# Layer-norm apply moved from the Pool engine to the Vector engine in the attention steps and the expert slot loop, with the slot's waits and index copies reordered

A Trainium2 kernel in raw Bass, reviewed for correctness before it was run.

## The reference

~~~python
import numpy as np
import jax
import jax.numpy as jnp
def _softmax(x, axis=-1):
    return jax.nn.softmax(x, axis=axis)
def _gelu(x):
    return jax.nn.gelu(x, approximate=True)
def _silu(x):
    return jax.nn.silu(x)
def _sigmoid(x):
    return jax.nn.sigmoid(x)
def _layernorm(x, axis=-1, eps=1e-05):
    m = jnp.mean(x, axis=axis, keepdims=True)
    v = jnp.var(x, axis=axis, keepdims=True)
    return (x - m) / jnp.sqrt(v + eps)
def _scatter_add(tgt, idx, src, axis=0):
    return tgt.at[idx].add(src)
def _segment_sum(src, seg, n):
    return jax.ops.segment_sum(src, seg, n)
kernel_name = 'mk_decoder_postln_d1_seqx_r4_242853'
def setup_inputs(seed: int=0):
    np.random.seed(seed)
    _w = jnp.asarray
    def _rec_inputs():
        import jax
        import jax.numpy as jnp
        _rk = jax.random.key(seed)
        x = 0.0002417 + 0.9998 * jax.random.normal(jax.random.fold_in(_rk, 1), (8, 112, 256), jnp.float32)
        _lenS = 112 - jax.random.randint(jax.random.fold_in(_rk, 7), (8,), 0, max(1, 112 // 4) + 1, jnp.int32)
        _lenS2 = 375 - jax.random.randint(jax.random.fold_in(_rk, 8), (8,), 0, max(1, 375 // 4) + 1, jnp.int32)
        _ctx_1024P = jax.random.normal(jax.random.fold_in(_rk, 11), (8, 16, 256), jnp.float32)
        _ctx_1024c = jax.random.dirichlet(jax.random.fold_in(_rk, 511), 0.3 * jnp.ones((16,), jnp.float32), (8, 375))
        _ctx_1024t = jnp.einsum('bsk,bkd->bsd', _ctx_1024c, _ctx_1024P)
        _ctx_1024t = _ctx_1024t * jax.lax.rsqrt(jnp.mean(jnp.square(_ctx_1024t)) + 1e-12) * 0.953939
        ctx_1024 = 7.22013e-05 + 1.00017 * (_ctx_1024t + 0.3 * jax.random.normal(jax.random.fold_in(_rk, 611), (8, 375, 256), jnp.float32))
        return (x, ctx_1024)
    x, ctx_1024 = _rec_inputs()
    def _L0_attn_setup():
        import jax, jax.numpy as jnp
        import numpy as np
        B, S, D = (4, 512, 256)
        SCALE = 1.0 / np.sqrt(D)
        key = jax.random.key(seed)
        k1, k2, k3 = jax.random.split(key, 3)
        x = jax.random.normal(k1, (B, S, D), dtype=jnp.float32)
        bound = 1.0 / np.sqrt(D)
        W_qk = jax.random.uniform(k2, (D, D), minval=-bound, maxval=bound, dtype=jnp.float32)
        W_v = jax.random.uniform(k3, (D, D), minval=-bound, maxval=bound, dtype=jnp.float32)
        alibi_slope = jnp.full((1,), 0.5, dtype=jnp.float32)
        return {'x': x, 'W_qk': W_qk, 'W_v': W_v, 'alibi_slope': alibi_slope}
    _L0_attn_all = _L0_attn_setup()
    _L0_attn_in = {k: v for k, v in _L0_attn_all.items() if k in ('W_qk', 'W_v', 'alibi_slope')}
    del _L0_attn_all
    def _L0_xattn_setup():
        import jax, jax.numpy as jnp
        import numpy as np
        D_MODEL = 256
        B, S = (4, 512)
        key = jax.random.key(seed)
        ks = jax.random.split(key, 10)
        s = 1.0 / np.sqrt(D_MODEL)
        return {'k': jax.random.normal(ks[0], (B, S, D_MODEL), jnp.float32), 'v': jax.random.normal(ks[1], (B, S, D_MODEL), jnp.float32), 'q': jax.random.normal(ks[2], (B, S, D_MODEL), jnp.float32), 'Wk': jax.random.normal(ks[3], (D_MODEL, D_MODEL), jnp.float32) * s, 'Wv': jax.random.normal(ks[4], (D_MODEL, D_MODEL), jnp.float32) * s, 'bv': jnp.zeros((D_MODEL,), jnp.float32), 'Wq': jax.random.normal(ks[5], (D_MODEL, D_MODEL), jnp.float32) * s, 'bq': jnp.zeros((D_MODEL,), jnp.float32), 'Wo': jax.random.normal(ks[6], (D_MODEL, D_MODEL), jnp.float32) * s, 'bo': jnp.zeros((D_MODEL,), jnp.float32)}
    _L0_xattn_all = _L0_xattn_setup()
    _L0_xattn_in = {k: v for k, v in _L0_xattn_all.items() if k in ('Wk', 'Wv', 'bv', 'Wq', 'bq', 'Wo', 'bo')}
    del _L0_xattn_all
    def _L0_ffn_setup():
        import jax, jax.numpy as jnp
        import numpy as np
        D_MODEL = 256
        D_FF = 1024
        NUM_EXPERTS = 8
        key = jax.random.key(seed)
        ks = jax.random.split(key, 8)
        scale_in = 1.0 / np.sqrt(D_MODEL)
        scale_ff = 1.0 / np.sqrt(D_FF)
        x = jax.random.normal(ks[0], (4, 512, D_MODEL), dtype=jnp.float32)
        gate_w = jax.random.uniform(ks[1], (NUM_EXPERTS, D_MODEL), jnp.float32, -scale_in, scale_in)
        gate_b = jax.random.uniform(ks[2], (NUM_EXPERTS,), jnp.float32, -scale_in, scale_in)
        expert_bias = jnp.zeros((NUM_EXPERTS,), dtype=jnp.float32)
        w1 = jax.random.uniform(ks[3], (NUM_EXPERTS, D_MODEL, D_FF), jnp.float32, -scale_in, scale_in)
        b1 = jax.random.uniform(ks[4], (NUM_EXPERTS, D_FF), jnp.float32, -scale_in, scale_in)
        w2 = jax.random.uniform(ks[5], (NUM_EXPERTS, D_FF, D_MODEL), jnp.float32, -scale_ff, scale_ff)
        b2 = jax.random.uniform(ks[6], (NUM_EXPERTS, D_MODEL), jnp.float32, -scale_ff, scale_ff)
        return {'x': x, 'gate_w': gate_w, 'gate_b': gate_b, 'expert_bias': expert_bias, 'w1': w1, 'b1': b1, 'w2': w2, 'b2': b2}
    _L0_ffn_all = _L0_ffn_setup()
    _L0_ffn_in = {k: v for k, v in _L0_ffn_all.items() if k in ('gate_w', 'gate_b', 'expert_bias', 'w1', 'b1', 'w2', 'b2')}
    del _L0_ffn_all
    return {'x': x, 'ctx_1024': ctx_1024, 'L0_attn_W_qk': _L0_attn_in['W_qk'], 'L0_attn_W_v': _L0_attn_in['W_v'], 'L0_attn_alibi_slope': _L0_attn_in['alibi_slope'], 'L0_xattn_Wk': _L0_xattn_in['Wk'], 'L0_xattn_Wv': _L0_xattn_in['Wv'], 'L0_xattn_bv': _L0_xattn_in['bv'], 'L0_xattn_Wq': _L0_xattn_in['Wq'], 'L0_xattn_bq': _L0_xattn_in['bq'], 'L0_xattn_Wo': _L0_xattn_in['Wo'], 'L0_xattn_bo': _L0_xattn_in['bo'], 'L0_ffn_gate_w': _L0_ffn_in['gate_w'], 'L0_ffn_gate_b': _L0_ffn_in['gate_b'], 'L0_ffn_expert_bias': _L0_ffn_in['expert_bias'], 'L0_ffn_w1': _L0_ffn_in['w1'], 'L0_ffn_b1': _L0_ffn_in['b1'], 'L0_ffn_w2': _L0_ffn_in['w2'], 'L0_ffn_b2': _L0_ffn_in['b2']}
def reference(x, ctx_1024, L0_attn_W_qk, L0_attn_W_v, L0_attn_alibi_slope, L0_xattn_Wk, L0_xattn_Wv, L0_xattn_bv, L0_xattn_Wq, L0_xattn_bq, L0_xattn_Wo, L0_xattn_bo, L0_ffn_gate_w, L0_ffn_gate_b, L0_ffn_expert_bias, L0_ffn_w1, L0_ffn_b1, L0_ffn_w2, L0_ffn_b2):
    import jax
    import jax.numpy as jnp
    def _L0_attn_ref(x, W_qk, W_v, alibi_slope):
        import jax, jax.numpy as jnp
        import numpy as np
        B, S, D = (4, 512, 256)
        SCALE = 1.0 / np.sqrt(D)
        seq_len = x.shape[1]
        scores = jnp.einsum('bqe,bke->bqk', x @ W_qk, x) * SCALE
        kpos = jnp.arange(seq_len, dtype=x.dtype)[None, :]
        qpos = jnp.arange(seq_len, dtype=x.dtype)[:, None]
        scores = scores + (kpos - qpos) * alibi_slope[0]
        causal = qpos >= kpos
        scores = jnp.where(causal, scores, -jnp.inf)
        attn = jax.nn.softmax(scores, axis=-1)
        v = x @ W_v.T
        return jnp.einsum('bqk,bkd->bqd', attn, v)
    def _L0_xattn_ref(k, v, q, Wk, Wv, bv, Wq, bq, Wo, bo):
        import jax, jax.numpy as jnp
        import numpy as np
        D_MODEL = 256
        B, S = (4, 512)
        kp = jnp.einsum('bsd,ed->bse', k, Wk)
        vp = jnp.einsum('bsd,ed->bse', v, Wv) + bv
        qp = jnp.einsum('bsd,ed->bse', q, Wq) + bq
        scale = 1.0 / jnp.sqrt(jnp.float32(kp.shape[-1]))
        scores = jnp.einsum('bqd,bkd->bqk', qp, kp) * scale
        probs = jax.nn.softmax(scores, axis=-1)
        ctx = jnp.einsum('bqk,bkd->bqd', probs, vp)
        return jnp.einsum('bqd,ed->bqe', ctx, Wo) + bo
    def _L0_ffn_ref(x, gate_w, gate_b, expert_bias, w1, b1, w2, b2):
        import jax, jax.numpy as jnp
        import numpy as np
        D_MODEL = 256
        D_FF = 1024
        NUM_EXPERTS = 8
        gate_logits = jnp.einsum('bsd,ed->bse', x, gate_w) + gate_b + expert_bias
        top_idx = jnp.argmax(gate_logits, axis=-1)
        out = jnp.zeros_like(x)
        for e in range(NUM_EXPERTS):
            mask = (top_idx == e)[..., None].astype(x.dtype)
            h = jax.nn.relu(jnp.einsum('bsd,df->bsf', x, w1[e]) + b1[e])
            y = jnp.einsum('bsf,fd->bsd', h, w2[e]) + b2[e]
            out = out + mask * y
        return out
    x = _layernorm(x + _L0_attn_ref(x, L0_attn_W_qk, L0_attn_W_v, L0_attn_alibi_slope), axis=-1)
    x = _layernorm(x + _L0_xattn_ref(ctx_1024, ctx_1024, x, L0_xattn_Wk, L0_xattn_Wv, L0_xattn_bv, L0_xattn_Wq, L0_xattn_bq, L0_xattn_Wo, L0_xattn_bo), axis=-1)
    x = _layernorm(x + _L0_ffn_ref(x, L0_ffn_gate_w, L0_ffn_gate_b, L0_ffn_expert_bias, L0_ffn_w1, L0_ffn_b1, L0_ffn_w2, L0_ffn_b2), axis=-1)
    return x
_drawn_inputs = setup_inputs
def setup_inputs(seed=0):
    import zlib
    import numpy as np
    out = dict(_drawn_inputs(seed))
    spreads = {'L0_xattn_bv': (0.0, 0.1),
     'L0_xattn_bq': (0.0, 0.1),
     'L0_xattn_bo': (0.0, 0.1),
     'L0_ffn_expert_bias': (0.0, 0.1)}
    factors = {'L0_ffn_b1': 3.987, 'L0_ffn_b2': 3.167}
    for name, (base, spread) in spreads.items():
        noise = np.random.default_rng([zlib.crc32(name.encode()), seed]).standard_normal(out[name].shape)
        drawn = base * np.exp(spread * noise) if base else spread * noise
        out[name] = jnp.asarray(drawn.astype(out[name].dtype))
    for name, factor in factors.items():
        out[name] = (out[name] * factor).astype(out[name].dtype)
    return out
~~~

## The kernel before

This version passed the check below.

Parts that the change does not touch are left out, as marked.

~~~python
from contextlib import ExitStack
import concourse.bass as bass
from concourse import mybir
F32 = mybir.dt.float32
BF16 = mybir.dt.bfloat16
F16 = mybir.dt.float16
I32 = mybir.dt.int32
U32 = mybir.dt.uint32
ALU = mybir.AluOpType
ACT = mybir.ActivationFunctionType
AX = mybir.AxisListType
P = 128
MASKED = -1.0e30
EPS = 1e-5
DROP = 4096
def decoder_layer(nc, x, ctx_in, w_qk, w_v, slope, wk, w_xv, bv, wq, bq, wo, bo,
                  gate_w, gate_b, expert_bias, w1, b1, w2, b2, out):
    B, S, D = x.shape
    SK = ctx_in.shape[1]
    E, _, F = w1.shape
    DC = D // P
    KC = 3
    SP_ = SK // KC
    FC = F // P
    N = B * S
    TILES = -(-N // P)
    SLOTS = TILES + E - 1
    COLS = SLOTS + 2
    WE = 2 * DC * F
    QW = WE // 4
    QF = F // 4
    SCALE = float(D) ** -0.5
    assert S <= P and SP_ * KC == SK and SP_ <= P and DC == 2 and FC * D == DC * F
    with ExitStack() as stack:
        def sb(name, shape, dt=F32):
            return stack.enter_context(nc.sbuf_tensor(name, shape, dt))
        def sem(name):
            return stack.enter_context(nc.semaphore(name))
        x2_rows = nc.dram_tensor("x2_rows", [N, D], F32, kind="Internal").ap()
        b2_parts = nc.dram_tensor("b2_parts", [3, E, D], BF16, kind="Internal").ap()
# ... lines 41 to 83 left out
        class Room:
            def __init__(self):
                self.at = 0
            def take(self, rows, *shape, dt=F32):
                n = 1
                for d in shape:
                    n *= d
                words = n if dt == F32 else n // 2
                v = work[0:rows, self.at:self.at + words]
                self.at += words
                assert self.at <= work.shape[1]
# ... lines 95 to 98 left out
                if len(shape) == 3:
                    v = v.rearrange("p (a b c) -> p a b c", b=shape[1], c=shape[2])
                return v
        own = sb("cw_own", [SP_, KC, D])
        room = Room()
        cw = [own[:, :, :], room.take(SP_, KC, D)]
        x_all = room.take(S, B, D)
        xT = room.take(P, DC, S)
        gT = room.take(P, DC, S)
        uT = room.take(P, DC, S)
        x1T = room.take(P, DC, S)
        rT = room.take(P, DC, S)
        cT = room.take(P, DC, SK)
        pc = room.take(S, SK)
        pcT = room.take(SP_, KC, S)
        ccT = room.take(P, DC, S)
        y2 = room.take(S, D)
        st = sb("st", [P, 64])
        logit = sb("logit", [S, B, E])
        oh16 = sb("oh16", [S, B, E], BF16)
        low16 = sb("low16", [S, P], BF16)
        ones16 = sb("ones16", [S, P], BF16)
        row_in = sb("row_in", [P, COLS], I32)
        row_out = sb("row_out", [P, COLS], I32)
        slot_expert = sb("slot_expert", [1, COLS], I32)
        slots_used = sb("slots_used", [1, 2], I32)
        idx_in = [sb(f"idx_in{u}", [P, 1], I32) for u in range(2)]
        idx_out = [sb(f"idx_out{u}", [P, 1], I32) for u in range(2)]
        room = Room()
        place16 = room.take(S, B, P, dt=F16)
        slot16 = room.take(S, B, 2, COLS, dt=F16)
        hid = room.take(P, F)
        hid_hi = room.take(P, FC, P, dt=F16)
        hid_lo = room.take(P, FC, P, dt=BF16)
        xg = [room.take(P, D) for u in range(2)]
        xgT_hi = room.take(P, DC, P, dt=F16)
        xgT_lo = room.take(P, DC, P, dt=BF16)
        y3 = room.take(P, D)
        y3n = [room.take(P, D) for u in range(2)]
        x_keep = room.take(P, D)
        bank = [stack.enter_context(nc.psum_tensor(f"bank{n}", [P, 512], F32)) for n in range(8)]
        def cols2(b, n=S):
            return bank[b][:, 0:DC * n].rearrange("p (c n) -> p c n", c=DC)
        names = """x0_in x_in xw_ready ctx_in0 ctx_in1 wqk_in wv_in
            slope_in a_in m_in gate_in b1_in b2_raw_in ident_ready ones_ready
            alibi_flat alibi_ready wide_ready tables_ready
            wvT_psum wvT_ready woT_psum woT_ready gwT_psum gwT_ready a_psum a_ready m_psum m_ready c_psum
            c_ready bx_psum bx_ready b1_ready b2_split b2_stored b2_in b2_zeroed
            stage_in0 stage_in1 stage_in2 stage_in3 hi_ready0 hi_ready1 hi_ready2 hi_ready3
            lo_ready0 lo_ready1 lo_ready2 lo_ready3
            xT_psum xT_ready gT_psum gT_ready sc_psum sc_biased sc_max p_ready p_inv pT_psum pT_ready
            uT_psum uT_ready out1_psum y1_ready y1_bn y1_agg y1_eps y1_rstd x1_ready x1b_ready
            x1T_psum x1T_ready rT_psum rT_ready cT_psum cT_ready sc2_psum sc2_max pc_ready pc_inv
            pcT_psum pcT_ready ccT_psum ccT_ready out2_psum y2_ready y2_bn y2_agg y2_eps y2_rstd x2_ready x2_stored
            x2T_psum x2T_ready gate_psum logit_ready
            route route2 hot_ready rank_psum table16_ready table_psum used_ready
            idx_ready0 idx_ready1 oidx_ready0 oidx_ready1 gathered0 gathered1 kept xgT_psum xgT_hi_ready xgT_lo_ready
            h0_psum h1_psum h2_psum h3_psum h0_ready h1_ready h2_ready h3_ready
            hi0_ready hi1_ready hi2_ready hi3_ready lo0_ready lo1_ready lo2_ready lo3_ready y3_psum y3_ready y3_bn y3_agg y3_eps y3_rstd o_ready
            scattered0 scattered1 passed""".split()
        s = {n: sem(n) for n in names}
        c_in = [s["ctx_in0"], s["ctx_in1"]]
        gathered = [s["gathered0"], s["gathered1"]]
        scattered = [s["scattered0"], s["scattered1"]]
        idx_ready = [s["idx_ready0"], s["idx_ready1"]]
        oidx_ready = [s["oidx_ready0"], s["oidx_ready1"]]
        def waited(e):
            e.sem_inc(s["passed"], 1)
        class Step:
# ... lines 168 to 171 left out
            def batch(self, k):
                n = self.n - k
                return n if not isinstance(n, int) or 0 <= n < B else None
            def half(self, k):
                side = (self.u - k) % 2
                return side, self.t + (self.u - k - side) // 2
        STAGES = 5
        FIRST = 4
        assert FIRST + E == B + STAGES - 1
        def part(w, e, q):
            return w[:, bass.ds(e * WE + q * QW, QW)]
        def staged(q):
            return stage[:, q * QW:(q + 1) * QW]
        def has_expert(p):
            return not isinstance(p.n, int) or p.n >= FIRST
        FULL = -(-(STAGES - 1) // 2)
        def run_steps(e, step, between=None):
# ... lines 189 to 199 left out
        def _(sp):
            def load_ctx(k, step):
# ... lines 202 to 204 left out
                sp.dma_start(cw[side].rearrange("p c d -> p (c d)") if side else cw[side][:, :, :].rearrange("p c d -> p (c d)"),
                             ctx_in[bass.ds(step.n - k, 1), :, :].rearrange("o (p c) d -> (o p) (c d)", c=KC)).then_inc(c_in[side], 16)
            def load_expert(e):
                if isinstance(e, int) and e == 0:
                    sp.wait_ge(s["bx_psum"], 1)
                    sp.wait_ge(s["m_psum"], 1)
                for q in range(4):
                    if not (isinstance(e, int) and e == 0):
                        sp.wait_ge(s[f"lo_ready{q}"], e)
                        sp.wait_ge(s[f"hi_ready{q}"], e)
                    if q < 2:
                        src = w1[bass.ds(e, 1), q * P:(q + 1) * P, :].rearrange("o p f -> p (o f)")
                        sp.dma_start(stage[:, q * QW:(q + 1) * QW], src).then_inc(s[f"stage_in{q}"], 16)
                    else:
                        h = q - 2
                        src = w2[bass.ds(e, 1), h * F // 2:(h + 1) * F // 2, :].rearrange("o (c p) d -> p (o c) d", p=P)
                        sp.dma_start(stage[:, q * QW:(q + 1) * QW].rearrange("p (c d) -> p c d", d=D), src).then_inc(s[f"stage_in{q}"], 16)
            def load(name, dst, src):
                sp.dma_start(dst, src, allow_slow_non_contiguous=True).then_inc(s[name], 16)
            def load_weight(name, dst, src):
                load(name, dst, src.rearrange("(c p) e -> p c e", p=P))
            def step(p):
                if p.g is not None:
                    sp.wait_ge(s["x2_ready"], p.g + 1)
                    sp.dma_start(x2_rows[bass.ds(p.g * S, S), :], x2[:, :]).then_inc(s["x2_stored"], 16)
                if p.batch(1) is not None and not (isinstance(p.n, int) and p.n < 3):
                    load_ctx(1, p)
                if not (isinstance(p.n, int) and p.n in (FIRST - 1 + E, *range(FIRST - 1))):
                    load_expert(p.n - FIRST + 1)
            sp.sem_inc(s["x2_stored"], 16)
            load("x0_in", x_all[:, 0, :], x[0])
            load_weight("wqk_in", wqk_s[:, :, :], w_qk)
# ... lines 237 to 242 left out
            load_ctx(0, Step(0, 0))
            load_weight("m_in", raw_wo, wo)
            load_weight("m_in", raw_xv, w_xv)
            load("m_in", bv_col[:, :], bv.rearrange("(c p) -> p c", p=P))
            load("m_in", bo_row[:, :], bo.rearrange("(o d) -> o d", o=1))
            load_ctx(0, Step(0, 1))
            load("gate_in", gw_raw[:, :], gate_w)
            load("gate_in", gb_raw[:, 0, :], gate_b.partition_broadcast(S))
            load("gate_in", gb_raw[:, 1, :], expert_bias.partition_broadcast(S))
            load("b1_in", b1_raw[:, :], b1.rearrange("e (c p) -> (e c) p", p=P))
            load("b2_raw_in", b2_raw[:, :], b2)
            run_steps(sp, step)
        @block.gpsimd
        def _(pool):
            pool.memset(ident[:, :], 0.0).then_inc(s["ident_ready"], 1)
            pool.wait_ge(s["ident_ready"], 1)
            pool.affine_select(out=ident[:, :], in_=ident[:, :], compare_op=ALU.not_equal, fill=1.0, base=0,
                               pattern=[[-1, P]], channel_multiplier=1).then_inc(s["ident_ready"], 1)
            def normalize(n, dst, y, rows, k):
                mean, var = st[0:rows, 8 * n + 1:8 * n + 2], st[0:rows, 8 * n + 2:8 * n + 3]
                pool.wait_ge(s[f"y{n}_agg"], k + 1)
                pool.tensor_tensor(var, var, st[0:rows, 40:41], ALU.add).then_inc(s[f"y{n}_eps"], 1)
                pool.wait_ge(s[f"y{n}_eps"], k + 1)
                pool.tensor_tensor(var, var, st[0:rows, 41:42], ALU.pow).then_inc(s[f"y{n}_rstd"], 1)
                pool.wait_ge(s[f"y{n}_rstd"], k + 1)
                waited(pool)
                return pool.tensor_scalar(dst, y, mean, var, ALU.subtract, ALU.mult)
            def split_lo(p, q):
                e = p.n - FIRST
                pool.wait_ge(s[f"hi_ready{q}"], e + 1)
                pool.wait_ge(s[f"stage_in{q}"], 16 * (e + 1))
                pool.tensor_tensor(part(w_lo, e, q), staged(q), part(w_hi, e, q), ALU.subtract).then_inc(s[f"lo_ready{q}"], 1)
            def add_bias(p):
                side, before = p.half(2)
                pool.wait_ge(s["x1_ready"], p.c + 1)
                if not (isinstance(before, int) and before == 0):
                    pool.wait_ge(s["y2_ready"], p.c - 1)
                pool.wait_ge(s["bx_ready"], 1)
                pool.tensor_tensor(x1b[side][:, :], x1[:, :], b_x[:, :], ALU.add).then_inc(s["x1b_ready"], 1)
            pool.iota(iota_i[:, 0:P], pattern=[[1, P]], base=0, channel_multiplier=-1).then_inc(s["ones_ready"], 1)
            pool.iota(iota_i[:, P:2 * P], pattern=[[1, P]], base=0, channel_multiplier=0).then_inc(s["ones_ready"], 1)
            pool.iota(iota_i[:, 2 * P:2 * P + B], pattern=[[S, B]], base=0, channel_multiplier=1).then_inc(s["ones_ready"], 1)
            pool.memset(st[:, 40:41], EPS).then_inc(s["ones_ready"], 1)
            pool.memset(st[:, 41:42], -0.5).then_inc(s["ones_ready"], 1)
            pool.memset(ones[:, :], 1.0).then_inc(s["ones_ready"], 1)
            pool.memset(ones3[:, :], 0.0).then_inc(s["ident_ready"], 1)
# ... lines 289 to 291 left out
            pool.wait_ge(s["ones_ready"], 8)
            pool.affine_select(out=low16[:, :], in_=ones16[:, :], compare_op=ALU.is_gt, fill=0.0, base=0,
                               pattern=[[1, P]], channel_multiplier=-1).then_inc(s["ones_ready"], 1)
            pool.wait_ge(s["alibi_flat"], 1)
            pool.affine_select(out=alibi[:, :], in_=alibi[:, :], compare_op=ALU.is_ge, fill=MASKED, base=0,
                               pattern=[[-1, S]], channel_multiplier=1).then_inc(s["alibi_ready"], 1)
            def copy_x(p):
                side, _ = p.half(0)
                if isinstance(p.a, int):
                    pool.wait_ge(s["x_in" if p.a else "x0_in"], 16)
                if not (isinstance(p.a, int) and p.a < 2):
                    pool.wait_ge(s["uT_psum"], p.a - 1)
                pool.tensor_tensor(xw[side][:, :], x_all[:, bass.ds(p.a, 1), :].rearrange("p o d -> p (o d)"),
                                   ones[0:S, 0:1].to_broadcast([S, D]), ALU.mult).then_inc(s["xw_ready"], 1)
            def step(p):
                if p.a is not None:
                    copy_x(p)
                if p.c is not None:
                    normalize(1, x1[:, :], y1[:, :], S, p.c).then_inc(s["x1_ready"], 1)
                if p.g is not None:
                    pool.wait_ge(s["x2_stored"], 16 * p.g + 16)
                    if not (isinstance(p.g, int) and p.g == 0):
                        pool.wait_ge(s["x2T_psum"], p.g)
                    normalize(2, x2[:, :], y2[:, :], S, p.g).then_inc(s["x2_ready"], 1)
                if p.c is not None:
                    add_bias(p)
                if has_expert(p):
                    split_lo(p, 0)
                    split_lo(p, 1)
            def between(n):
                if n == 1:
                    pool.memset(b2_rows[:, :].bitcast(F32), 0.0).then_inc(s["b2_zeroed"], 1)
                if n == 3:
                    pool.wait_ge(s["b2_split"], 1)
                    pool.dma_start(b2_parts.rearrange("n e d -> e n d"), b2_split[:, :, :]).then_inc(s["b2_stored"], 16)
            run_steps(pool, step, between)
            pool.wait_ge(s["b2_stored"], 16)
            pool.wait_ge(s["b2_zeroed"], 1)
            pool.dma_start(b2_rows[0:3, :], b2_parts.rearrange("n e d -> n (e d)")).then_inc(s["b2_in"], 16)
            last_row = pool.to_reg(N - 1)
            def gather(u, k):
                pool.wait_ge(idx_ready[u], k + 1)
                waited(pool)
                pool.indirect_dma_start(xg[u], None, x2_rows, bass.IndirectOffsetOnAxis(ap=idx_in[u][:, :].bitcast(U32), axis=0),
                                        bounds_check=last_row, oob_is_err=False).then_inc(gathered[u], 16)
            def keep(u, k):
                pool.wait_ge(gathered[u], 16 * (k + 1))
                pool.wait_ge(s["y3_ready"], 2 * k + u + 1)
                waited(pool)
                pool.tensor_scalar(x_keep, xg[u], 1.0, 0.0, ALU.mult, ALU.add).then_inc(s["kept"], 1)
                pool.wait_ge(s["xgT_psum"], 2 * k + u + 1)
            pool.wait_ge(s["x2_stored"], 16 * (B + 1))
            gather(0, 0)
            gather(1, 0)
            pool.wait_ge(s["used_ready"], 2)
            used = pool.value_load(slots_used[0:1, 0:1], min_val=TILES, max_val=SLOTS)
            with pool.Fori(0, SLOTS // 2) as t:
                for u in range(2):
                    with pool.If(2 * t + u < used):
                        keep(u, t)
                        gather(u, t + 1)
                        normalize(3, y3n[u], y3, P, 2 * t + u).then_inc(s["o_ready"], 1)
                        pool.wait_ge(s["o_ready"], 2 * t + u + 1)
                        pool.wait_ge(oidx_ready[u], t + 1)
                        waited(pool)
                        pool.indirect_dma_start(out.rearrange("b s d -> (b s) d"),
                                                bass.IndirectOffsetOnAxis(ap=idx_out[u][:, :].bitcast(U32), axis=0),
                                                y3n[u], None, bounds_check=last_row, oob_is_err=False).then_inc(scattered[u], 16)
            for u in range(2):
                slots = (used + 1 - u) // 2
                pool.wait_ge(scattered[u], 16 * slots)
                pool.wait_ge(gathered[u], 16 * (slots + 1))
        @block.scalar
        def _(act):
            def copy(dst, src, scale=1.0):
                return act.activation(dst, src, ACT.Copy, scale=scale)
            def split_hi(p, q):
                e = p.n - FIRST
                act.wait_ge(s[f"stage_in{q}"], 16 * (e + 1))
                copy(part(w_hi, e, q), staged(q)).then_inc(s[f"hi_ready{q}"], 1)
            def step(p):
# ... lines 373 to 395 left out
                if p.g is not None:
                    act.wait_ge(s["x2T_psum"], p.g + 1)
                    copy(x2T[:, :, :], cols2(7)).then_inc(s["x2T_ready"], 1)
                if p.c is not None:
# ... lines 400 to 405 left out
                if p.a is not None:
                    act.wait_ge(s["sc_max"], p.a + 1)
                    act.activation(pr[:, :], sc[:, :], ACT.Exp, bias=st[0:S, 0:1], accum_out=st[0:S, 1:2]).then_inc(s["p_ready"], 1)
                if has_expert(p):
                    split_hi(p, 1)
                if p.c is not None:
                    act.wait_ge(s["sc2_max"], p.c + 1)
                    act.activation(pc[:, :], bank[5][0:S, 0:SK], ACT.Exp, bias=st[0:S, 2:3], accum_out=st[0:S, 3:4]).then_inc(s["pc_ready"], 1)
            def between(n):
                if n == 1:
# ... lines 416 to 438 left out
            act.wait_ge(s["used_ready"], 2)
            used = act.value_load(slots_used[0:1, 0:1], min_val=TILES, max_val=SLOTS)
            with act.Fori(0, SLOTS // 2) as t:
                for u in range(2):
                    n = 2 * t + u
                    with act.If(n < used):
                        e = act.value_load(slot_expert[0:1, bass.ds(n, 1)], min_val=0, max_val=E - 1)
                        for q in range(4):
                            act.wait_ge(s[f"h{q}_psum"], n + 1)
                            for k in range(FC // 4):
                                c = q * FC // 4 + k
                                last = act.activation(hid[:, c * P:(c + 1) * P], bank[q][:, k * P:(k + 1) * P], ACT.Relu,
                                                      bias=b1T[:, bass.ds(e * FC + c, 1)])
                            last.then_inc(s[f"h{q}_ready"], 1)
                        xg_evacuated(n + 1)
        @block.vector
        def _(dve):
            done = [0]
            def link(ins):
                done[0] += 1
                ins.then_inc(s["route"], 1)
                dve.wait_ge(s["route"], done[0])
            dve.wait_ge(s["ones_ready"], 9)
            dve.wait_ge(s["slope_in"], 16)
            dve.tensor_copy(num[:, :], iota_i[0:S, P:2 * P])
            dve.tensor_copy(num16[:, :], iota_i[0:S, P:2 * P])
            link(dve.tensor_copy(sc[:, :], iota_i[0:S, 0:S]))
            dve.tensor_scalar(alibi[:, :], sc[:, :], slope_c[:, 0:1], None, ALU.mult).then_inc(s["alibi_flat"], 1)
            def ln_mean(n, y, rows, k):
                part = st[0:rows, 38 + 6 * n:44 + 6 * n]
                dve.wait_ge(s[f"y{n}_ready"], k + 1 + (n == 3))
                dve.bn_stats(part, y).then_inc(s[f"y{n}_bn"], 1)
            def ln_merge(n, rows, k):
                part = st[0:rows, 38 + 6 * n:44 + 6 * n]
                dve.wait_ge(s[f"y{n}_bn"], k + 1)
                waited(dve)
                dve.bn_aggr(st[0:rows, 8 * n + 1:8 * n + 3], part).then_inc(s[f"y{n}_agg"], 1)
            def split_hi(p, q):
                e = p.n - FIRST
                dve.wait_ge(s[f"stage_in{q}"], 16 * (e + 1))
                dve.tensor_copy(part(w_hi, e, q), staged(q)).then_inc(s[f"hi_ready{q}"], 1)
            def split_lo(p, q):
                e = p.n - FIRST
                dve.wait_ge(s[f"hi_ready{q}"], e + 1)
                dve.wait_ge(s[f"stage_in{q}"], 16 * (e + 1))
                dve.tensor_tensor(part(w_lo, e, q), staged(q), part(w_hi, e, q), ALU.subtract).then_inc(s[f"lo_ready{q}"], 1)
            def step(p):
                if p.b is not None:
                    dve.wait_ge(s["p_ready"], p.b + 1)
                    dve.reciprocal(st[0:S, 4:5], st[0:S, 1:2]).then_inc(s["p_inv"], 1)
                if p.d is not None:
                    dve.wait_ge(s["pc_ready"], p.d + 1)
                    dve.reciprocal(st[0:S, 5:6], st[0:S, 3:4]).then_inc(s["pc_inv"], 1)
                if has_expert(p):
                    split_hi(p, 0)
                    split_hi(p, 3)
                    split_lo(p, 3)
                if p.c is not None:
                    dve.wait_ge(s["cT_psum"], p.c + 1)
                    dve.tensor_copy(cT[:, 1, :], bank[6][:, 0:SK]).then_inc(s["cT_ready"], 1)
                if p.a is not None:
                    dve.wait_ge(s["sc_psum"], p.a + 1)
                    dve.wait_ge(s["alibi_ready"], 1)
                    dve.tensor_tensor(sc[:, :], bank[3][0:S, 0:S], alibi[:, :], ALU.add).then_inc(s["sc_biased"], 1)
                    dve.wait_ge(s["sc_biased"], p.a + 1)
                    dve.tensor_reduce(st[0:S, 0:1], sc[:, :], AX.X, ALU.max, negate=True).then_inc(s["sc_max"], 1)
                if has_expert(p):
                    split_lo(p, 2)
                if p.g is not None:
                    dve.wait_ge(s["gate_psum"], p.g + 1)
                    dve.wait_ge(s["logit_ready"], 1)
                    dve.tensor_tensor(logit[:, bass.ds(p.g, 1), :].rearrange("p o e -> p (o e)"), bank[7][0:S, 0:E],
                                      gb[:, :], ALU.add).then_inc(s["logit_ready"], 1)
                if p.c is not None:
                    dve.wait_ge(s["sc2_psum"], p.c + 1)
                    dve.tensor_reduce(st[0:S, 2:3], bank[5][0:S, 0:SK], AX.X, ALU.max, negate=True).then_inc(s["sc2_max"], 1)
                if p.b is not None:
                    dve.wait_ge(s["out1_psum"], p.b + 1)
                    dve.wait_ge(s["p_inv"], p.b + 1)
                    dve.wait_ge(s["x0_in"], 16)
                    dve.wait_ge(s["x_in"], 16)
                    dve.scalar_tensor_tensor(y1[:, :], bank[4][0:S, 0:D], st[0:S, 4:5],
                                             x_all[:, bass.ds(p.b, 1), :].rearrange("p o d -> p (o d)"),
                                             ALU.mult, ALU.add).then_inc(s["y1_ready"], 1)
                    ln_mean(1, y1[:, :], S, p.b)
                if p.d is not None:
                    dve.wait_ge(s["out2_psum"], p.d + 1)
                    dve.wait_ge(s["pc_inv"], p.d + 1)
                    dve.wait_ge(s["x1b_ready"], p.d + 1)
                    dve.scalar_tensor_tensor(y2[:, :], bank[6][0:S, 0:D], st[0:S, 5:6], x1b[p.half(3)[0]][:, :],
                                             ALU.mult, ALU.add).then_inc(s["y2_ready"], 1)
                if p.b is not None:
                    ln_merge(1, S, p.b)
                if p.d is not None:
                    ln_mean(2, y2[:, :], S, p.d)
                if p.d is not None:
                    ln_merge(2, S, p.d)
            def between(n):
# ... lines 537 to 541 left out
                if n != 2:
                    return
                dve.wait_ge(s["b2_raw_in"], 16)
                hi, mid, low = (b2_split[:, n, :] for n in range(3))
# ... lines 546 to 560 left out
            def need(n):
                dve.wait_ge(s["route2"], n)
            def rows(v, n):
                return v.unsqueeze(1).to_broadcast([S, n, v.shape[-1]])
            def cols(v, n):
# ... lines 566 to 581 left out
            need(do(dve.tensor_reduce(pick, hot, AX.X, ALU.max)))
            dve.tensor_tensor(oh16[:, :, :], cols(pick, E), rows(back, B), ALU.is_equal).then_inc(s["hot_ready"], 1)
            is_hot = do(dve.tensor_tensor(hot, cols(pick, E), rows(back, B), ALU.is_equal))
            more = room(E, TILES)
# ... lines 586 to 597 left out
            need(is_hot)
            b = do(dve.tensor_tensor(rank, hot, bank[0][0:S, 0:B * E].rearrange("p (b e) -> p b e", e=E), ALU.mult))
            need(a)
            a = do(dve.tensor_reduce(tiles, more, AX.X, ALU.add))
            need(b)
            b = do(dve.tensor_reduce(mine, rank, AX.X, ALU.add))
            need(a)
            a = do(dve.tensor_tensor(before, earlier, rows(tiles, E), ALU.mult))
            need(b)
            b = do(dve.tensor_tensor(over, cols(mine, TILES - 1), rows(bound[:, 1:TILES], B), ALU.is_ge))
            need(a)
            a = do(dve.tensor_reduce(first, before, AX.X, ALU.add))
            need(b)
            b = do(dve.tensor_reduce(tile, over, AX.X, ALU.add))
            need(a)
            a = do(dve.tensor_tensor(rank, hot, rows(first, B), ALU.mult))
            need(b)
            b = do(dve.scalar_tensor_tensor(place, tile, -float(P), mine, ALU.mult, ALU.add))
            need(a)
            a = do(dve.tensor_reduce(base, rank, AX.X, ALU.add))
# ... lines 618 to 624 left out
            need(a)
            need(do(dve.tensor_tensor(slot16[:, :, 1, :], rows(num[:, 0:COLS], B), cols(slot, COLS), ALU.is_equal)))
            dve.tensor_tensor(slot16[:, :, 0, :], slot16[:, :, 1, :], cols(token, COLS), ALU.mult).then_inc(s["table16_ready"], 1)
            starts = room(COLS, E - 1)
            owner = room(COLS)
            total = room(1)
            a = do(dve.tensor_tensor(starts, cols(num[:, 0:COLS], E - 1), rows(first[:, 1:E], COLS), ALU.is_ge))
            b = do(dve.tensor_reduce(total, tiles, AX.X, ALU.add))
            need(a)
            a = do(dve.tensor_reduce(owner, starts, AX.X, ALU.add))
            need(b)
            dve.tensor_copy(slots_used[:, 0:1], total[0:1, :]).then_inc(s["used_ready"], 1)
            need(a)
            dve.tensor_copy(slot_expert[:, :], owner[0:1, :]).then_inc(s["used_ready"], 1)
            dve.wait_ge(s["table_psum"], 1)
            for u in range(2):
                dve.tensor_copy(idx_in[u][:, :], bank[5][:, u:u + 1]).then_inc(idx_ready[u], 1)
            unused = y3[:, 0:COLS]
            need(do(dve.tensor_scalar(unused, bank[5][:, COLS:2 * COLS], -float(DROP), float(DROP), ALU.mult, ALU.add)))
            do(dve.tensor_copy(row_in[:, :], bank[5][:, 0:COLS]))
            need(do(dve.tensor_tensor(row_out[:, :], bank[5][:, 0:COLS], unused, ALU.add)))
            dve.sem_inc(s["y3_ready"], 1)
            def flat(v):
                return v.rearrange("p c n -> p (c n)")
            def xg_rest(n):
                dve.wait_ge(s["xgT_hi_ready"], n + 1)
                dve.tensor_tensor(xgT_lo, cols2(6, P), xgT_hi, ALU.subtract).then_inc(s["xgT_lo_ready"], 1)
            def slot(t, u):
                n = 2 * t + u
                dve.wait_ge(s["kept"], n + 1)
                dve.tensor_copy(idx_in[u][:, :], row_in[:, bass.ds(n + 2, 1)]).then_inc(idx_ready[u], 1)
                if not (isinstance(t, int) and t == 0):
                    dve.wait_ge(scattered[u], 16 * t)
                dve.tensor_copy(idx_out[u][:, :], row_out[:, bass.ds(n, 1)]).then_inc(oidx_ready[u], 1)
                for q in range(4):
                    at = slice(q * QF, (q + 1) * QF)
                    dve.wait_ge(s[f"h{q}_ready"], n + 1)
                    dve.tensor_copy(flat(hid_hi)[:, at], hid[:, at]).then_inc(s[f"hi{q}_ready"], 1)
                    dve.wait_ge(s[f"hi{q}_ready"], n + 1)
                    dve.tensor_tensor(flat(hid_lo)[:, at], hid[:, at], flat(hid_hi)[:, at], ALU.subtract).then_inc(s[f"lo{q}_ready"], 1)
                xg_rest(n + 1)
                dve.wait_ge(s["y3_psum"], n + 1)
                dve.tensor_tensor(y3, bank[4][:, 0:D], x_keep, ALU.add).then_inc(s["y3_ready"], 1)
                ln_mean(3, y3, P, n)
                ln_merge(3, P, n)
            xg_rest(0)
            dve.wait_ge(s["used_ready"], 2)
            used = dve.value_load(slots_used[0:1, 0:1], min_val=TILES, max_val=SLOTS)
            for u in range(2):
                slot(0, u)
            with dve.Fori(1, SLOTS // 2) as t:
                for u in range(2):
                    with dve.If(2 * t + u < used):
                        slot(t, u)
        @block.tensor
        def _(pe):
            def mm(dst, lhsT, rhs, k, last):
                return pe.matmul(dst, lhsT, rhs, start=(k == 0), stop=(k == last))
            def project(dst, weights, act_T):
                for e in range(DC):
                    for d in range(DC):
                        last = mm(dst[:, e, :], weights[:, d, e * P:(e + 1) * P], act_T[:, d, :], d, DC - 1)
                return last
            def flip(b, src, rows):
                for d in range(DC):
                    last = pe.transpose(cols2(b, rows)[:, d, :], src[:, d * P:(d + 1) * P], ident[0:rows, 0:rows])
                return last
            def flip_weights(b, src):
                dst = bank[b][:, :].rearrange("p (c d) -> p c d", c=DC)
                for d in range(DC):
                    for e in range(DC):
                        last = pe.transpose(dst[:, d, e * P:(e + 1) * P], src[:, e, d * P:(d + 1) * P], ident[:, :])
                return last
            def step(p):
                if p.b is not None:
# ... lines 700 to 706 left out
                if p.b is not None:
                    pe.wait_ge(s["pT_ready"], p.b + 1)
                    if not (isinstance(p.b, int) and p.b == 0):
                        pe.wait_ge(s["y1_ready"], p.b)
                    for d in range(DC):
# ... lines 712 to 723 left out
                if p.c is not None:
                    pe.wait_ge(s["x1_ready"], p.c + 1)
                    pe.wait_ge(s["sc_biased"], p.c + 2 if p.batch(1) is not None else B)
                    flip(3, x1, S).then_inc(s["x1T_psum"], 1)
                if p.a is not None:
                    pe.wait_ge(s["xT_ready"], p.a + 1)
                    pe.wait_ge(s["wqk_in"], 16)
                    project(cols2(0), wqk_s, xT).then_inc(s["gT_psum"], 1)
                if p.g is not None:
                    pe.wait_ge(s["x2_ready"], p.g + 1)
                    pe.wait_ge(s["logit_ready"], p.g + 1)
                    flip(7, x2, S).then_inc(s["x2T_psum"], 1)
                if p.c is not None:
                    side, before = p.half(2)
# ... lines 738 to 834 left out
            def slot(t, u):
# ... lines 836 to 851 left out
                for c in range(FC):
# ... lines 853 to 858 left out
                    pe.matmul(bank[4][:, 0:D], hid_hi[:, c, :], w_lo[:, at], start=False, stop=False)
                pe.matmul(bank[4][:, 0:D], ones3[:, :], b2_rows[:, bass.ds(e * D, D)], start=False, stop=True).then_inc(s["y3_psum"], 1)
            with pe.Fori(0, SLOTS // 2) as t:
                for u in range(2):
                    with pe.If(2 * t + u < used):
                        slot(t, u)
_INS = ["x", "ctx_1024", "L0_attn_W_qk", "L0_attn_W_v", "L0_attn_alibi_slope", "L0_xattn_Wk", "L0_xattn_Wv",
        "L0_xattn_bv", "L0_xattn_Wq", "L0_xattn_bq", "L0_xattn_Wo", "L0_xattn_bo", "L0_ffn_gate_w", "L0_ffn_gate_b",
        "L0_ffn_expert_bias", "L0_ffn_w1", "L0_ffn_b1", "L0_ffn_w2", "L0_ffn_b2"]
def kernel(**inputs):
# ... lines 869 to 873 left out
    for name in _INS:
        a = np.ascontiguousarray(inputs[name])
        arrays[f"in_{name}"] = a
        args.append(nc.dram_tensor(f"in_{name}", a.shape, mybir.dt.from_np(a.dtype), kind="ExternalInput").ap())
    out = nc.dram_tensor("out_0", inputs["x"].shape, F32, kind="ExternalOutput").ap()
# ... lines 879 to 882 left out
~~~

## The change

The last step of each layer norm, `(y - mean) * rstd`, moves from Pool to the Vector engine, which runs it faster. Pool keeps only the small epsilon add and the power for rstd. In the expert loop the apply for slot n-1 runs inside slot n, after the second quarter of the hidden split, so the Vector engine does not idle while Pool computes rstd. The index copies and the `kept` wait move later in the slot to fit, and one apply after the loop finishes the last slot.

~~~diff
--- before.py
+++ after.py
@@ -133,9 +133,10 @@
         xg = [room.take(P, D) for u in range(2)]
         xgT_hi = room.take(P, DC, P, dt=F16)
         xgT_lo = room.take(P, DC, P, dt=BF16)
         y3 = room.take(P, D)
-        y3n = [room.take(P, D) for u in range(2)]
+        y3n_both = room.take(P, 2 * D)
+        y3n = [y3n_both[:, 0:D], y3n_both[:, D:2 * D]]
         x_keep = room.take(P, D)
         bank = [stack.enter_context(nc.psum_tensor(f"bank{n}", [P, 512], F32)) for n in range(8)]
         def cols2(b, n=S):
             return bank[b][:, 0:DC * n].rearrange("p (c n) -> p c n", c=DC)
@@ -257,17 +258,14 @@
             pool.memset(ident[:, :], 0.0).then_inc(s["ident_ready"], 1)
             pool.wait_ge(s["ident_ready"], 1)
             pool.affine_select(out=ident[:, :], in_=ident[:, :], compare_op=ALU.not_equal, fill=1.0, base=0,
                                pattern=[[-1, P]], channel_multiplier=1).then_inc(s["ident_ready"], 1)
-            def normalize(n, dst, y, rows, k):
-                mean, var = st[0:rows, 8 * n + 1:8 * n + 2], st[0:rows, 8 * n + 2:8 * n + 3]
+            def rstd(n, k, rows):
+                var = st[0:rows, 8 * n + 2:8 * n + 3]
                 pool.wait_ge(s[f"y{n}_agg"], k + 1)
                 pool.tensor_tensor(var, var, st[0:rows, 40:41], ALU.add).then_inc(s[f"y{n}_eps"], 1)
                 pool.wait_ge(s[f"y{n}_eps"], k + 1)
                 pool.tensor_tensor(var, var, st[0:rows, 41:42], ALU.pow).then_inc(s[f"y{n}_rstd"], 1)
-                pool.wait_ge(s[f"y{n}_rstd"], k + 1)
-                waited(pool)
-                return pool.tensor_scalar(dst, y, mean, var, ALU.subtract, ALU.mult)
             def split_lo(p, q):
                 e = p.n - FIRST
                 pool.wait_ge(s[f"hi_ready{q}"], e + 1)
                 pool.wait_ge(s[f"stage_in{q}"], 16 * (e + 1))
@@ -306,14 +304,11 @@
             def step(p):
                 if p.a is not None:
                     copy_x(p)
                 if p.c is not None:
-                    normalize(1, x1[:, :], y1[:, :], S, p.c).then_inc(s["x1_ready"], 1)
+                    rstd(1, p.c, S)
                 if p.g is not None:
-                    pool.wait_ge(s["x2_stored"], 16 * p.g + 16)
-                    if not (isinstance(p.g, int) and p.g == 0):
-                        pool.wait_ge(s["x2T_psum"], p.g)
-                    normalize(2, x2[:, :], y2[:, :], S, p.g).then_inc(s["x2_ready"], 1)
+                    rstd(2, p.g, S)
                 if p.c is not None:
                     add_bias(p)
                 if has_expert(p):
                     split_lo(p, 0)
@@ -349,9 +344,9 @@
                 for u in range(2):
                     with pool.If(2 * t + u < used):
                         keep(u, t)
                         gather(u, t + 1)
-                        normalize(3, y3n[u], y3, P, 2 * t + u).then_inc(s["o_ready"], 1)
+                        rstd(3, 2 * t + u, P)
                         pool.wait_ge(s["o_ready"], 2 * t + u + 1)
                         pool.wait_ge(oidx_ready[u], t + 1)
                         waited(pool)
                         pool.indirect_dma_start(out.rearrange("b s d -> (b s) d"),
@@ -472,8 +467,12 @@
                 part = st[0:rows, 38 + 6 * n:44 + 6 * n]
                 dve.wait_ge(s[f"y{n}_bn"], k + 1)
                 waited(dve)
                 dve.bn_aggr(st[0:rows, 8 * n + 1:8 * n + 3], part).then_inc(s[f"y{n}_agg"], 1)
+            def ln_apply(n, dst, y, rows, k):
+                dve.wait_ge(s[f"y{n}_rstd"], k + 1)
+                return dve.tensor_scalar(dst, y, st[0:rows, 8 * n + 1:8 * n + 2], st[0:rows, 8 * n + 2:8 * n + 3],
+                                         ALU.subtract, ALU.mult)
             def split_hi(p, q):
                 e = p.n - FIRST
                 dve.wait_ge(s[f"stage_in{q}"], 16 * (e + 1))
                 dve.tensor_copy(part(w_hi, e, q), staged(q)).then_inc(s[f"hi_ready{q}"], 1)
@@ -488,8 +487,15 @@
                     dve.reciprocal(st[0:S, 4:5], st[0:S, 1:2]).then_inc(s["p_inv"], 1)
                 if p.d is not None:
                     dve.wait_ge(s["pc_ready"], p.d + 1)
                     dve.reciprocal(st[0:S, 5:6], st[0:S, 3:4]).then_inc(s["pc_inv"], 1)
+                if p.c is not None:
+                    if not (isinstance(p.c, int) and p.c == 0):
+                        dve.wait_ge(s["x1b_ready"], p.c)
+                    ln_apply(1, x1[:, :], y1[:, :], S, p.c).then_inc(s["x1_ready"], 1)
+                if p.g is not None:
+                    dve.wait_ge(s["x2_stored"], 16 * p.g + 16)
+                    ln_apply(2, x2[:, :], y2[:, :], S, p.g).then_inc(s["x2_ready"], 1)
                 if has_expert(p):
                     split_hi(p, 0)
                     split_hi(p, 3)
                     split_lo(p, 3)
@@ -648,22 +654,26 @@
                 return v.rearrange("p c n -> p (c n)")
             def xg_rest(n):
                 dve.wait_ge(s["xgT_hi_ready"], n + 1)
                 dve.tensor_tensor(xgT_lo, cols2(6, P), xgT_hi, ALU.subtract).then_inc(s["xgT_lo_ready"], 1)
+            def y3n_apply(dst, k):
+                ln_apply(3, dst, y3, P, k).then_inc(s["o_ready"], 1)
             def slot(t, u):
                 n = 2 * t + u
-                dve.wait_ge(s["kept"], n + 1)
-                dve.tensor_copy(idx_in[u][:, :], row_in[:, bass.ds(n + 2, 1)]).then_inc(idx_ready[u], 1)
-                if not (isinstance(t, int) and t == 0):
-                    dve.wait_ge(scattered[u], 16 * t)
-                dve.tensor_copy(idx_out[u][:, :], row_out[:, bass.ds(n, 1)]).then_inc(oidx_ready[u], 1)
                 for q in range(4):
                     at = slice(q * QF, (q + 1) * QF)
                     dve.wait_ge(s[f"h{q}_ready"], n + 1)
                     dve.tensor_copy(flat(hid_hi)[:, at], hid[:, at]).then_inc(s[f"hi{q}_ready"], 1)
                     dve.wait_ge(s[f"hi{q}_ready"], n + 1)
                     dve.tensor_tensor(flat(hid_lo)[:, at], hid[:, at], flat(hid_hi)[:, at], ALU.subtract).then_inc(s[f"lo{q}_ready"], 1)
+                    if q == 1 and not (isinstance(n, int) and n == 0):
+                        y3n_apply(y3n[1 - u], n - 1)
+                dve.tensor_copy(idx_in[u][:, :], row_in[:, bass.ds(n + 2, 1)]).then_inc(idx_ready[u], 1)
+                if not (isinstance(t, int) and t == 0):
+                    dve.wait_ge(scattered[u], 16 * t)
+                dve.tensor_copy(idx_out[u][:, :], row_out[:, bass.ds(n, 1)]).then_inc(oidx_ready[u], 1)
                 xg_rest(n + 1)
+                dve.wait_ge(s["kept"], n + 1)
                 dve.wait_ge(s["y3_psum"], n + 1)
                 dve.tensor_tensor(y3, bank[4][:, 0:D], x_keep, ALU.add).then_inc(s["y3_ready"], 1)
                 ln_mean(3, y3, P, n)
                 ln_merge(3, P, n)
@@ -675,8 +685,9 @@
             with dve.Fori(1, SLOTS // 2) as t:
                 for u in range(2):
                     with dve.If(2 * t + u < used):
                         slot(t, u)
+            y3n_apply(y3n_both[:, bass.ds((used + 1) % 2 * D, D)], used - 1)
         @block.tensor
         def _(pe):
             def mm(dst, lhsT, rhs, k, last):
                 return pe.matmul(dst, lhsT, rhs, start=(k == 0), stop=(k == last))
~~~

## The check

The check is the build for the chip, then a run in the instruction-level simulator with its race detector on. The run must end, and the outputs must be finite and agree with the reference within bounds. The ways it can end:

A. it passes
B. a data race: two accesses to the same memory (SBUF, PSUM or DRAM) that nothing orders, a PSUM bank conflict among them
C. a semaphore race: a wait that different increments can meet, or an increment or clear that is not ordered with a wait and can change what the wait sees
D. deadlock or hang: instructions wait on each other for ever, whether the build finds the cycle, the simulator stops, or the run times out
E. NaN or inf turns up in an output or on the way
F. wrong values: finite, but they differ from the reference by more than the check allows
G. a read of memory that was never written or still holds another tile's data, or an access out of bounds
H. the build refuses the kernel: no space, an operand or instruction that the hardware rules do not allow, or a check of the builder such as low-precision accumulation
I. the chip stops the program with an error

## The review, before the run

**Attention steps**
- `x1`: the Vector engine now writes it. Pool's read of the previous batch is covered by `dve.wait_ge(s["x1b_ready"], p.c)`. PE's `flip(3, x1, S)` is covered because the previous Vector step waited for `sc2_psum`, which follows that flip.
- `x2`: the store is covered by `x2_stored >= 16*g+16`, with 16 preloaded by SP. The dropped `x2T_psum` wait is replaced by the previous step's `gate_psum` wait, since the gate matmul follows the flip.
- `y1`, `y2`, mean and var: `y{n}_rstd` orders Pool's pow before the apply. The next `bn_aggr` comes after the apply, through `sc2_psum` or `gate_psum`.
- Deadlock: Pool's rstd in step n needs `y1_agg` and `y2_agg` from step n-1, `uT_psum` from PE step n-1, the loads of `x`, and Pool's own earlier work, `add_bias` and `split_lo` of step n-1 among it. None of these needs Vector step n, so there is no cycle.

**Slot loop, counts**
- The apply for n-1 waits for `y3_rstd >= n`, which Pool slot n-1 gives before it blocks on `o_ready >= n`.
- Pool then runs `keep` for n, so `kept >= n+1` is reachable after quarter 1. At its old place, ahead of the apply, that wait would have deadlocked.
- The gather for n+1 is issued in Pool slot n-1 before the `o_ready` wait, so PE is fed.
- Tail: `(used + 1) % 2` equals `(used - 1) % 2`, so the side is right and `o_ready` ends at `used`. `%` on a register value is not seen elsewhere in the shown code, which is a small build risk.

**Slot loop, buffers**
- `y3n[1-u]`: slot n-1 already waited for `scattered` on that side. Safe.
- `y3`: the apply for n-1 leads to `o_ready`, then Pool slot n, then `kept`, then the next `y3` write. Safe.
- `idx_in[u]`: rewritten before the `kept` wait. `h3_ready` for n implies PE flipped `xg[u]`, hence gather n has landed (PE's wait is in omitted lines). Safe.
- `idx_out[u]`: still behind `scattered[u] >= 16*t`.

**Least trusted: `xg[u]` between `keep` and the next gather**

Pool's `pool.tensor_scalar(x_keep, xg[u], ...)` reads `xg[u]` and increments `kept`. Pool then waits for `xgT_psum`, which covers only PE's read, and for `idx_ready[u] >= t+2`. Then it issues `pool.indirect_dma_start(xg[u], ...)`, which overwrites the buffer.

Before the change the Vector engine waited for `kept >= n+1` before the copy that raises `idx_ready[u]`. The path keep → `kept` → `idx_in` copy → `idx_ready` → gather therefore ordered the read before the DMA write.

Now the copy and its increment come before `dve.wait_ge(s["kept"], n + 1)`. For slot 2 (t=1, u=0), `idx_ready0` can reach 3 once the quarters of slot 2 are split. `kept` may still be 2, and nothing between `keep` and the gather waits for it.

Program order on Pool does not close this. The Trainium skill's GPSIMD Engine Reference says an instruction's completion gates what waits on its semaphore and does not hold back the next Pool instruction. The kernel follows that rule elsewhere: Pool waits on its own `b2_zeroed` before a DMA into the same buffer. Pool does no later compute between the two whose completion it waits for.

Values would probably still be right, because a DMA starts slowly. A happens-before detector should report the pair. If it accepts issue order on one engine for a read followed by a DMA write, the kernel passes.

**Other**
- `y3n_both` takes the same 512 words as the two old tiles.
- The arithmetic is the same fp32 subtract and multiply, with no new uninitialised reads.
- `ln_apply` omits `waited(dve)`. The existing alibi `tensor_scalar` also follows a wait directly.

Chances: A 33%, B 53%, C 2%, D 4%, E 1%, F 1%, G 1%, H 5%, I 0%.

Forecast: B

## The result

The version failed with a data race.

~~~text
RaceCondition: Single-core race (core 0)
WRITE(work) without proper synchronization with prior op READ(work) which is Pool instruction #88, but this WRITE is only synchronized with Pool instructions through #84. The current op is SDMA packets on SWDGE queue 0 (qPoolDynamic) engines 0,1,2,3,4,5,6,7,8,9,10,11,12,13,14,15 (#4 on engine 0).
Prior Instruction I-468 :  PL TensorScalarPtr out=[dt.float32@work_set+4224:[[5888, 128], [1, 256]]] in=[dt.float32@work_set+2688:[[5888, 128], [1, 256]], 1, 0] op0=AluOpType.mult reverse0=False op1=AluOpType.add reverse1=False apply_transpose=False is_tensor_scalar_addr=False is_scalar_tensor_tensor=False is_tensor_tensor_scan=False negate_second_output=False  update:S[kept]++1
Current Instruction I-474 :  PL DMACopy out=[dt.float32@work_set+2688:[[5888, 128], [1, 256]]] in=[dt.float32@x2_rows_set:[[256, 896], [1, 256]], dt.uint32@idx_in0_set:[[1, 128], [1, 1]], R[Pool_val_895_431]] queue=qPoolDynamic mode=Copy oob_is_err=False cce_op=AluOpType.bypass single_packet=False ant_dge_precooked=False  update:S[gathered0]+=16
~~~

## The repair

A later version passed the same check. Against the failing version:

~~~diff
--- before.py
+++ after.py
@@ -328,18 +328,19 @@
                 pool.wait_ge(idx_ready[u], k + 1)
                 waited(pool)
                 pool.indirect_dma_start(xg[u], None, x2_rows, bass.IndirectOffsetOnAxis(ap=idx_in[u][:, :].bitcast(U32), axis=0),
                                         bounds_check=last_row, oob_is_err=False).then_inc(gathered[u], 16)
             def keep(u, k):
                 pool.wait_ge(gathered[u], 16 * (k + 1))
                 pool.wait_ge(s["y3_ready"], 2 * k + u + 1)
                 waited(pool)
                 pool.tensor_scalar(x_keep, xg[u], 1.0, 0.0, ALU.mult, ALU.add).then_inc(s["kept"], 1)
+                pool.wait_ge(s["kept"], 2 * k + u + 1)
                 pool.wait_ge(s["xgT_psum"], 2 * k + u + 1)
             pool.wait_ge(s["x2_stored"], 16 * (B + 1))
             gather(0, 0)
             gather(1, 0)
             pool.wait_ge(s["used_ready"], 2)
             used = pool.value_load(slots_used[0:1, 0:1], min_val=TILES, max_val=SLOTS)
             with pool.Fori(0, SLOTS // 2) as t:
                 for u in range(2):
                     with pool.If(2 * t + u < used):
~~~

## Why

**The fault**

In Pool's `keep`, `pool.tensor_scalar(x_keep, xg[u], 1.0, 0.0, ALU.mult, ALU.add).then_inc(s["kept"], 1)` reads `xg[u]`. In the next call, `gather(u, t + 1)`, `pool.indirect_dma_start(xg[u], None, x2_rows, ...)` overwrites the same buffer. After the change nothing makes that DMA wait until the read has completed.

The waits between the two are these.

- `pool.wait_ge(s["xgT_psum"], 2 * k + u + 1)` shows that PE has finished with `xg[u]`. It says nothing about Pool's own read.
- `pool.wait_ge(idx_ready[u], k + 1)` in `gather` shows that the Vector engine has written the next indices.

Before the change the second wait carried the order. The Vector slot began with `dve.wait_ge(s["kept"], n + 1)` and then made the `idx_in[u]` copy that increments `idx_ready[u]`. The chain was: read done, `kept`, Vector copy, `idx_ready[u]`, gather.

The change moved the `kept` wait below `xg_rest(n + 1)`, after that copy. `idx_ready[u]` can now rise for slot n before `kept` has reached n+1.

The hole is open from the first slot. For t=0, u=0, `gather(0, 1)` needs `idx_ready0 >= 2`. One increment comes from the set-up copy and one from Vector slot 0. Slot 0 makes its copy before it waits for `kept >= 1`. Every later slot has the same shape.

**The message**

The offsets can be counted in the second `Room`.

| Tile | Words | Starts at |
|---|---|---|
| `place16` | 512 | 0 |
| `slot16` | 128 | 512 |
| `hid` | 1024 | 640 |
| `hid_hi` | 512 | 1664 |
| `hid_lo` | 512 | 2176 |
| `xg[0]` | 256 | 2688 |

Continuing the count puts `x_keep` at 4224. The prior instruction reads `work_set+2688`, writes `work_set+4224` and updates `S[kept]`, so it is `keep` on `xg[0]`. The current one writes `work_set+2688` using `idx_in0` and updates `S[gathered0]`, so it is the gather on side 0.

"only synchronized with Pool instructions through #84" says that the read, #88, is not among the Pool instructions known to be complete. The message does not name the trip or the path by which #84 is known.

**The repair**

The one added line is `pool.wait_ge(s["kept"], 2 * k + u + 1)`, directly after the read. Keeps run in slot order, so slot n = 2k+u raises `kept` to n+1, which is the value awaited. Pool now issues the gather only after its own read has completed.

This is a cure, not a silencer, because the DMA waits for the completion of the instruction that reads the buffer. It cannot block for ever: the increment belongs to an instruction that Pool has already issued, with no wait between.

The Vector order stays as the change left it. Restoring the `kept` wait to the top of the slot would not do (not run). Pool's slot n-1 comes first and blocks on `o_ready >= n`, and `keep` for n lies behind it. The Vector engine gives that `o_ready` only inside slot n, after quarter 1. It would then wait for a `keep` that Pool cannot reach.

**Not settled**

The repaired version passed, so the rest of the move holds under this check. No run shows whether the unrepaired order ever gives wrong values.

## On a chip

Whether the hazard exists on the chip too is not settled: the Trainium skill's GPSIMD Engine Reference says a Pool instruction's completion does not hold back the next one, but nothing shown says that the gather could overwrite rows of `xg[u]` that are still being copied. Its DMA page gives a first byte of about 1 µs on this path, longer than a copy of 256 elements should take at the rates given, so harm is probably rare, if it occurs at all. No hardware run is shown.

## The review in hindsight

The review named the cause and forecast B. The deciding step was to follow what the moved `kept` wait had ordered besides `x_keep`: "The path keep → `kept` → `idx_in` copy → `idx_ready` → gather therefore ordered the read before the DMA write." It then checked what remained in Pool between the read and the DMA, found only PE's `xgT_psum` and the early `idx_ready[u]`, and refused program order as a substitute.

The kernel's own wait on `b2_zeroed` before a DMA into the buffer that Pool had cleared earlier supported that. The worked example used slot 2. The same count already works in slot 0, where `idx_ready0` reaches 2 before `kept` is awaited, so the race needed no second trip.

## What to carry to other kernels

When a wait moves past an instruction that increments another semaphore, list everyone who waits on that second semaphore: they may have been relying on the moved wait through it. Here a Vector wait on `kept` was what kept Pool's own DMA off a buffer that Pool was still reading. Issue order on one engine does not order a compute read before a DMA that the same engine starts later, so let the engine wait on the completion semaphore of its own read.
